# A change to a kernel

A Trainium2 kernel in raw Bass. Each change is traced through the code before it is run; then its result is given, and at the end why.

## The inputs

The reference program's inputs, by name, type and shape:

~~~text
x: float32 [4, 256, 128]
ctx_768: float32 [4, 512, 96]
g_xattn: float32 [2]
g_ffn: float32 [2]
L0_xattn_Wq: float32 [128, 128]
L0_xattn_bq: float32 [128]
L0_xattn_Wk: float32 [96, 128]
L0_xattn_bk: float32 [128]
L0_xattn_Wv: float32 [96, 128]
L0_xattn_bv: float32 [128]
L0_ffn_w_gate: float32 [352, 128]
L0_ffn_w_up: float32 [352, 128]
L0_ffn_w_down: float32 [128, 352]
L1_xattn_Wq: float32 [128, 128]
L1_xattn_bq: float32 [128]
L1_xattn_Wk: float32 [96, 128]
L1_xattn_bk: float32 [128]
L1_xattn_Wv: float32 [96, 128]
L1_xattn_bv: float32 [128]
L1_xattn_W1: float32 [128, 256]
L1_xattn_b1: float32 [256]
L1_xattn_W2: float32 [256, 128]
L1_xattn_b2: float32 [128]
L1_ffn_Wr: float32 [128, 8]
L1_ffn_W1: float32 [8, 128, 512]
L1_ffn_b1: float32 [8, 512]
L1_ffn_W2: float32 [8, 512, 128]
L1_ffn_b2: float32 [8, 128]
~~~

## The kernel

This version passes the check below. Parts that the changes do not touch are left out, as marked.

~~~python
from contextlib import ExitStack
import concourse.bass as bass
from concourse import mybir
ALU = mybir.AluOpType
ACT = mybir.ActivationFunctionType
AX_X = mybir.AxisListType.X
F32 = mybir.dt.float32
BF16 = mybir.dt.bfloat16
I32 = mybir.dt.int32
U32 = mybir.dt.uint32
P = 128
B, LQ, D = 4, 256, 128
LK, DT = 512, 96
NT = LQ // P
NC = LK // P
H, DH = 16, 8
HG, NG = 4, 4
FI = 352
QB = 16
E, F = 8, 512
# ... lines 21 to 27 left out
STACK = len(Q_PARTS) * DH
ROWS = STACK + 3
PAY = 2 * D + 4
# ... lines 31 to 43 stand in the diff
    STEPS += [(_o + 8, f"n_split{_g}"), (_o + 10, f"nT{_g}"), (_o + 11, f"n_move{_g}")]
    STEPS += [(_o + 13 + i, f"e{_g}_{i}") for i in range(8)] + [(_o + 22, f"values{_g}")]
STEPS += [(BACK + 26, "x2b"), (BACK + 15, "live"),
# ... lines 47 to 55 left out
class Steps:
    def __init__(self, sem, names):
        self.sem, self.names, self.made = sem, names, 0
        self.at = {n: i + 1 for i, n in enumerate(names)}
        assert len(self.at) == len(names)
    def step(self, b, name):
        self.made += 1
        assert self.made == b * len(self.names) + self.at[name], (b, name, self.made)
        return self.sem, 1
# ... lines 65 to 83 stand in the diff
UNITS = [f"e{g}_{i}" for g in range(NG) for i in range(8)]
T_PE = ["oT0", "oT1", "outT", "w1", "w2", "dT", "logit", "rank"]
T_DVE = (["orc0", "o0", "orc1", "o1", "x3"] + ln_names("d")
# ... lines 87 to 93 stand in the diff
        def sb(name, shape, dt=F32):
            return ctx.enter_context(nc.sbuf_tensor(name, shape, dt))
        def pb(name, shape, dt=F32):
            return ctx.enter_context(nc.psum_tensor(name, shape, dt))
        def sem(name):
            return ctx.enter_context(nc.semaphore(name))
# ... lines 100 to 105 left out
        ones = sb("ones", [P, P])
# ... lines 107 to 115 left out
        gains = sb("gains", [P, 4])
        wq0 = sb("wq0", [P, P])
        wk0 = sb("wk0", [DT + 1, P])
        wv0 = sb("wv0", [DT + 1, P])
        wq1 = sb("wq1", [P, P])
        wk1 = sb("wk1", [DT + 1, P])
        wv1 = sb("wv1", [DT + 1, P])
        bq = sb("bq", [P, 1])
        bqs = sb("bqs", [P, 2])
# ... lines 125 to 129 left out
        NQW = 6 * D + FI
# ... lines 131 to 137 left out
        x_in = sb("x_in", [P, B * LQ])
        ctxT = sb("ctxT", [DT + 1, LK])
        k0T = sb("k0T", [P, LK])
        k1T = sb("k1T", [P, LK])
        k1r = sb("k1r", [P, LK])
        k1p = sb("k1p", [P, 3 * LK], BF16)
        v0 = sb("v0", [P, NC * D])
        v_ring = sb("v_ring", [P, 3 * NC * D])
        v_live = sb("v_live", [P, NC * H * 32])
        stat = sb("stat", [P, 4 * NT * 6])
        mv = sb("mv", [P, 4 * NT * 2])
        ve = sb("ve", [P, 4 * NT])
        rstd = sb("rstd", [P, 4 * NT])
        ln_a = sb("ln_a", [P, LQ])
        ln_b = sb("ln_b", [P, LQ])
        ln_c = sb("ln_c", [P, LQ])
# ... lines 154 to 161 left out
        x1_ring = sb("x1_ring", [P, 2 * LQ])
# ... lines 163 to 173 left out
        xqT = sb("xqT", [P, LQ])
# ... lines 175 to 179 left out
        x2 = x_in
        q1T = sb("q1T", [P, LQ])
        q1r = sb("q1r", [P, LQ])
        q1p = sb("q1p", [P, 3 * LQ], BF16)
# ... lines 184 to 189 left out
        pT = sb("pT", [P, 2 * HG * NC * LQ])
        qw_in, w_norm, w_exp, w_add = (pT[:, i * NQW:(i + 1) * NQW] for i in range(4))
# ... lines 192 to 197 left out
        w_amax, w_scale, w_bump, w_inv = (room(NQW // QB) for _ in range(4))
        wq1_in, wk1_in = room(D), room(D)[0:DT + 1]
        bq1_in, bq1_row = room(D)[0:1], room(D)[0:1]
        b12, b12r = room(F + D)[0:E], room(F + D)[0:E]
# ... lines 202 to 209 left out
        pay = sb("pay", [P, NT * PAY])
# ... lines 211 to 245 left out
        tg = sb("tg", [P, 4])
# ... lines 247 to 251 left out
        psB = pb("psB", [P, 2 * 512])
        psC = pb("psC", [P, 512])
        psD = pb("psD", [P, 512])
        psG = pb("psG", [P, 512])
        psX = pb("psX", [P, 512])
        ape, aact = Steps(sem("a_pe"), A_PE), Steps(sem("a_act"), A_ACT)
# ... lines 258 to 264 stand in the diff
        scoresT, probs = Steps(sem("scoresT_ready"), UNITS), Steps(sem("probs_ready"), UNITS)
        values, ou_ready = Steps(sem("values_ready"), GROUPS), Steps(sem("ou_ready"), GROUPS)
        x2b_ready, live = Steps(sem("x2b_ready"), ["x2b"]), Steps(sem("v_live_ready"), ["live"])
        tpe, tact = Steps(sem("tail_pe"), T_PE), Steps(sem("tail_act"), T_ACT)
        tdve, tpool = Steps(sem("tail_dve"), T_DVE), Steps(sem("tail_pool"), T_POOL)
        ctx_loaded, x_loaded, x_rest_loaded = sem("ctx_loaded"), sem("x_loaded"), sem("x_rest_loaded")
        wk_loaded, wv_loaded, wq_loaded, w1_loaded, w_loaded = (sem("wk_loaded"), sem("wv_loaded"), sem("wq_loaded"),
                                                                sem("w1_loaded"), sem("w_loaded"))
        qw_loaded, ew_loaded, b12_loaded = sem("qw_loaded"), sem("ew_loaded"), sem("b12_loaded")
        g_loaded, b_rows_loaded = sem("g_loaded"), sem("b_rows_loaded")
        ones_done, consts = sem("ones_done"), sem("consts")
        kp_stored, qp_stored = sem("kp_stored"), sem("qp_stored")
        qk_loaded = [sem(f"qk_loaded{g}") for g in range(NG)]
        ks_ones, pad_ready, v_pad = sem("ks_ones"), sem("pad_ready"), sem("v_pad")
        nm_loaded = [sem(f"nm_loaded{g}") for g in range(NG)]
        table_cleared, ids_scattered, rows_stored = sem("table_cleared"), sem("ids_scattered"), sem("rows_stored")
        set_dve, set_act, set_pe = sem("set_dve"), sem("set_act"), sem("set_pe")
        w_dve, bias_dve, tg_ready, perm_ready, bq1_ready, bqs_ready = (sem("w_dve"), sem("bias_dve"), sem("tg_ready"),
                                                                       sem("perm_ready"), sem("bq1_ready"),
                                                                       sem("bqs_ready"))
# ... lines 285 to 305 left out
        def load_parts(sp, b, dst, dram, g, w):
            n = len(Q_PARTS)
            src = dram[b * n * P:(b + 1) * n * P, :].rearrange("(r h) m -> r h m", h=H)[:, g * HG:(g + 1) * HG, :]
            sp.dma_start(r3(dst[0:STACK, g * HG * w:(g + 1) * HG * w], HG), src).then_inc(qk_loaded[g], 16)
        @block.sync
        def _(sp):
            def load(dst, src, loaded):
                if len(src.shape) == 1:
                    src = src.rearrange("(a d) -> a d", a=1) if dst.shape[0] == 1 else src.rearrange("(d a) -> d a", a=1)
                sp.dma_start(dst, src).then_inc(loaded, 16)
# ... lines 316 to 331 stand in the diff
            load(ff_b1[:, 0:1], a["L1_xattn_b1"][0:P], w_loaded)
            load(ff_b1[:, 1:2], a["L1_xattn_b1"][P:2 * P], w_loaded)
            load(ff_w2[:, :, :], a["L1_xattn_W2"].rearrange("(c p) d -> p c d", p=P), w_loaded)
# ... lines 335 to 339 left out
            def ctxT(b):
                if 0 < b < B - 1:
                    sp.wait_ge(*ape.after(b, "ctxT"))
                    load_ctx(sp, b + 1)
            def k1_store(b):
                sp.wait_ge(*k1_parts.after(b, "k1c"))
# ... lines 346 to 352 stand in the diff
                def f(b):
                    if g == 0:
                        sp.wait_ge(kp_stored, 48 * (b + 1))
                        sp.wait_ge(qp_stored, 48 * (b + 1))
# ... lines 357 to 393 left out
        def mm(o, l, r, start=True, stop=True, **k):
            return nc.tensor.matmul(o, l, r, start=start, stop=stop, **k)
        def transposes(o, i, n, w=P):
            for c in range(n):
                last = nc.tensor.transpose(o[:, c * P:(c + 1) * P], i[:, c * w:(c + 1) * w], ident[:, :])
            return last
        def pe_steps(pe):
            s = {}
            def step(name):
                return lambda f: s.__setitem__(name, f)
            @step("ctxT")
            def _(b):
                pe.wait_ge(ctx_loaded, 16 * b + 16)
                if b:
                    pe.wait_ge(*adve.after(b - 1, "x11"))
                for c in range(NC):
# ... lines 410 to 436 stand in the diff
                if b == 0:
                    pe.wait_ge(wq_loaded, 32)
                pe.wait_ge(*aact.after(b, "aT"))
                mm(psD[:, 0:LQ], wq0[:, :], lnT[:, :]).then_inc(*ape.step(b, "q0"))
            for t in range(NT):
                @step(f"s{t}")
                def _(b, t=t):
                    pe.wait_ge(*(aact.after(b, "q0") if t == 0 else adve.after(b, "x10")))
                    mm(psD[:, :], q0T[:, t * P:(t + 1) * P], k0T[:, :]).then_inc(*ape.step(b, f"s{t}"))
                @step(f"pT{t}")
                def _(b, t=t):
                    pe.wait_ge(*aact.after(b, f"p{t}"))
# ... lines 449 to 454 stand in the diff
                    last.then_inc(*ape.step(b, f"pv{t}"))
            @step("w_turn")
            def _(b):
# ... lines 458 to 462 left out
                for c in range(3):
                    w = min(P, FI - c * P)
                    last = nc.tensor.transpose(psB[0:w, c * P:(c + 1) * P], w_add[:, 6 * D + c * P:6 * D + c * P + w],
                                               ident[:, :])
                last.then_inc(set_pe, 1)
            @step("xqT")
            def _(b):
                if b:
                    pe.wait_ge(*bact.after(b - 1, "q1"))
                pe.wait_ge(*apool.after(b, "xq_out"))
                transposes(psG, xq, NT).then_inc(*bpe.step(b, "xqT"))
            for t in range(NT):
                @step(f"gate{t}")
                def _(b, t=t):
                    if b == 0 and t == 0:
                        pe.wait_ge(set_act, 3)
                    pe.wait_ge(*(bact.after(b, "xqT") if t == 0 else bdve.after(b, "h0")))
                    mm(psG[:, 0:FI], xqT[:, t * P:(t + 1) * P], guT[:, 0:FI]).then_inc(*bpe.step(b, f"gate{t}"))
                @step(f"up{t}")
                def _(b, t=t):
                    pe.wait_ge(*bdve.after(b, f"u{t}"))
                    mm(psG[:, 0:FI], xqT[:, t * P:(t + 1) * P], guT[:, FI:2 * FI]).then_inc(*bpe.step(b, f"up{t}"))
                @step(f"hqT{t}")
                def _(b, t=t):
                    pe.wait_ge(*(bpool.after(b, "hq_out") if t == 0 else bdve.after(b, "x20")))
                    for c in range(3):
                        w = min(P, FI - c * P)
                        last = nc.tensor.transpose(psG[0:w, c * P:(c + 1) * P],
# ... lines 491 to 493 left out
                def _(b, t=t):
                    pe.wait_ge(*bact.after(b, f"hqT{t}"))
                    for c in range(3):
                        w = min(P, FI - c * P)
                        last = mm(psG[:, 0:D], hqT[0:w, c * P:(c + 1) * P], downT[0:w, c * D:(c + 1) * D], c == 0, c == 2)
# ... lines 499 to 505 stand in the diff
                pe.wait_ge(*bact.after(b, "cT"))
                mm(psG[:, 0:LQ], wq1[:, :], lnT[:, :]).then_inc(*bpe.step(b, "q1"))
            for g in range(NG):
# ... lines 509 to 555 left out
                def _(b, g=g):
# ... lines 557 to 565 left out
                    for c in range(NC):
                        for j in range(HG):
                            v = v_live[:, (c * H + HG * g + j) * 32:(c * H + HG * g + j + 1) * 32]
                            o = (((g % 2) * HG + j) * NC + c) * LQ
                            last = mm(psC[32 * j:32 * j + 32, 0:LQ], v, pT[:, o:o + LQ], c == 0, c == NC - 1,
                                      skip_group_check=True)
                    last.then_inc(*values.step(b, f"g{g}"))
            for t in range(NT):
                @step(f"oT{t}")
                def _(b, t=t):
                    if t:
                        pe.wait_ge(*tdve.after(b, "o0"))
                    else:
# ... lines 579 to 584 stand in the diff
                    last.then_inc(*tpe.step(b, f"oT{t}"))
            @step("outT")
            def _(b):
                pe.wait_ge(*tdve.after(b, "o1"))
                transposes(psX, o1, NT).then_inc(*tpe.step(b, "outT"))
            @step("w1")
            def _(b):
# ... lines 592 to 594 left out
                for c in range(2):
                    last = mm(psX[:, c * LQ:(c + 1) * LQ], ff_w1[:, c * D:(c + 1) * D], oT[:, :])
                last.then_inc(*tpe.step(b, "w1"))
            @step("w2")
            def _(b):
                pe.wait_ge(*tact.after(b, "h1"))
                for t in range(NT):
                    for c in range(2):
                        last = mm(psX[:, t * D:(t + 1) * D], hT[:, c * LQ + t * P:c * LQ + (t + 1) * P], ff_w2[:, c, :],
                                  c == 0, c == 1)
# ... lines 605 to 611 stand in the diff
            @step("logit")
            def _(b):
                pe.wait_ge(*tact.after(b, "dT"))
                for t in range(NT):
                    last = mm(psX[:, t * E:(t + 1) * E], dT[:, t * P:(t + 1) * P], wr[:, :])
                last.then_inc(*tpe.step(b, "logit"))
            @step("rank")
            def _(b):
# ... lines 620 to 623 left out
                for half in range(2):
                    mm(psX[:, (2 + half) * E:(3 + half) * E], onesb[:, :], onehot[:, 0:E], True, False)
                    last = mm(psX[:, (2 + half) * E:(3 + half) * E], onesb[:, :], onehot[:, E:2 * E], False, True)
# ... lines 627 to 660 left out
        def _(pe):
            pe.wait_ge(consts, 2)
            s = pe_steps(pe)
            v1_step = s["v1"]
            def v1(b):
                if b == 0:
                    pe.wait_ge(consts, CONSTS)
                    pe.wait_ge(perm_ready, 3)
                    mm(psB[:, 0:1], bq1_row, ones[0:1, 0:1]).then_inc(bq1_ready, 1)
                v1_step(b)
            s["v1"] = v1
            walk(s)
            pe.wait_ge(ew_loaded, 32)
# ... lines 674 to 683 left out
        def act_steps(act):
# ... lines 685 to 703 stand in the diff
                nc.scalar.copy(lnT[:, :], psD[:, 0:LQ]).then_inc(*aact.step(b, "aT"))
            @step("q0")
# ... lines 706 to 712 stand in the diff
                @step(f"s{t}")
                def _(b, t=t):
                    act.wait_ge(*adve.after(b, f"mx{t}"))
                    act.wait_ge(*ape.after(b, f"s{t}"))
                    nc.scalar.activation(p0[:, :], psD[:, :], ACT.Exp, bias=nmx0[:, t:t + 1],
                                         accum_out=sum0[:, t:t + 1]).then_inc(*aact.step(b, f"p{t}"))
                @step(f"pT{t}")
                def _(b, t=t):
                    act.wait_ge(*ape.after(b, f"pT{t}"))
                    nc.scalar.copy(p0T[:, :], psD[:, :]).then_inc(*aact.step(b, f"pT{t}"))
                @step(f"gate{t}")
                def _(b, t=t):
                    act.wait_ge(*bpe.after(b, f"gate{t}"))
                    nc.scalar.activation(th[:, :], psG[:, 0:FI], ACT.Tanh, scale=0.5).then_inc(*bact.step(b, f"th{t}"))
                @step(f"hqT{t}")
                def _(b, t=t):
                    act.wait_ge(*bpe.after(b, f"hqT{t}"))
                    nc.scalar.copy(hqT[:, 0:2 * P], psG[:, 0:2 * P])
                    nc.scalar.copy(hqT[0:FI - 2 * P, 2 * P:3 * P],
                                   psG[0:FI - 2 * P, 2 * P:3 * P]).then_inc(*bact.step(b, f"hqT{t}"))
# ... lines 733 to 744 left out
            def _(b):
                act.wait_ge(*bpe.after(b, "xqT"))
                nc.scalar.copy(xqT[:, :], psG[:, 0:LQ]).then_inc(*bact.step(b, "xqT"))
            @step("cT")
            def _(b):
                act.wait_ge(*bpe.after(b, "cT"))
                nc.scalar.copy(lnT[:, :], psG[:, 0:LQ]).then_inc(*bact.step(b, "cT"))
# ... lines 752 to 761 stand in the diff
                    def _(b, g=g, i=i):
# ... lines 763 to 781 left out
            def _(b):
                act.wait_ge(*tpe.after(b, "outT"))
                nc.scalar.copy(oT[:, :], psX[:, 0:LQ]).then_inc(*tact.step(b, "outT"))
            @step("w1")
            def _(b):
                act.wait_ge(*tpe.after(b, "w1"))
                for c in range(2):
                    nc.scalar.activation(hT[:, c * LQ:(c + 1) * LQ], psX[:, c * LQ:(c + 1) * LQ], ACT.Relu,
                                         bias=ff_b1[:, c:c + 1]).then_inc(*tact.step(b, f"h{c}"))
            @step("dT")
            def _(b):
                act.wait_ge(*tpe.after(b, "dT"))
                nc.scalar.copy(dT[:, :], psX[:, 0:LQ]).then_inc(*tact.step(b, "dT"))
            @step("route")
            def _(b):
                act.wait_ge(*tdve.after(b, "lsub"))
                nc.scalar.activation(lexp[:, :], lsub[:, :], ACT.Exp).then_inc(*tact.step(b, "lexp"))
# ... lines 799 to 804 left out
        def _(act):
            def load(dst, src, loaded):
# ... lines 807 to 838 stand in the diff
            with act.Fori(1, TILES // RING) as i:
                for u in range(RING):
                    act_tile(act, i, u)
        def dve_stat(dve, b, steps, p, src, n):
            for t in range(NT):
                o = (n * NT + t) * 6
                nc.vector.bn_stats(stat[:, o:o + 6], src(t)).then_inc(*steps.step(b, f"{p}_stat{t}"))
            for t in range(NT):
# ... lines 847 to 858 stand in the diff
                i.then_inc(*steps.step(b, f"{p}_{x}"))
            done(nc.vector.tensor_reduce(q_amax[:, 0:nb], src.rearrange("p (n i) -> p n i", i=QB), AX_X, ALU.max,
                                         apply_absolute_value=True), "amax")
            dve.wait_ge(*steps.after(b, f"{p}_amax"))
            done(nc.vector.tensor_scalar(q_scale[:, 0:nb], q_amax[:, 0:nb], 1.0 / 6.0, 1e-12, ALU.mult, ALU.max), "scale")
# ... lines 864 to 879 left out
        def dve_steps(dve):
            s = {}
            def step(name):
                return lambda f: s.__setitem__(name, f)
            def x(b, t):
                return x_in[:, b * LQ + t * P:b * LQ + (t + 1) * P]
            def x1(b, t):
                return x1_ring[:, (b % 2) * LQ + t * P:(b % 2) * LQ + (t + 1) * P]
            @step("a_stat")
            def _(b):
# ... lines 890 to 900 stand in the diff
                    dve.wait_ge(*ape.after(b, f"s{t}"))
                    nc.vector.tensor_reduce(nmx0[:, t:t + 1], psD[:, :], AX_X, ALU.max,
                                            negate=True).then_inc(*adve.step(b, f"mx{t}"))
# ... lines 904 to 917 left out
                def _(b, t=t):
                    dve.wait_ge(*bact.after(b, f"th{t}"))
                    nc.vector.scalar_tensor_tensor(u[:, :], th[:, :], 1.0, psG[:, 0:FI], ALU.add,
                                                   ALU.mult).then_inc(*bdve.step(b, f"u{t}"))
                @step(f"up{t}")
                def _(b, t=t):
                    dve.wait_ge(*bdve.after(b, f"u{t}"))
                    dve.wait_ge(*bpe.after(b, f"up{t}"))
                    nc.vector.scalar_tensor_tensor(hid[:, t * FI:(t + 1) * FI], u[:, :], 0.5, psG[:, 0:FI],
                                                   ALU.mult, ALU.mult).then_inc(*bdve.step(b, f"h{t}"))
                @step(f"down{t}")
                def _(b, t=t):
                    dve.wait_ge(*bpe.after(b, f"down{t}"))
                    nc.vector.scalar_tensor_tensor(x2[:, b * LQ + t * P:b * LQ + (t + 1) * P], psG[:, 0:D], tg[:, 2:3],
                                                   x1(b, t), ALU.mult, ALU.add).then_inc(*bdve.step(b, f"x2{t}"))
                @step(f"oT{t}")
                def _(b, t=t):
# ... lines 935 to 939 left out
                    nc.vector.tensor_tensor(r3(o1[:, t * D:(t + 1) * D], H), o[:, :, 0:DH],
                                            wide(orc[:, t * H:(t + 1) * H], DH), ALU.mult).then_inc(*tdve.step(b, f"o{t}"))
            @step("b_stat")
# ... lines 943 to 954 stand in the diff
                dve_quant_round(dve, b, adve, apool, "xq", LQ)
            @step("hq_scale")
            def _(b):
                dve.wait_ge(*bdve.after(b, "h1"))
                dve_quant_scale(dve, b, bdve, "hq", hid[:, :], NH)
            @step("hq_round")
            def _(b):
                dve_quant_round(dve, b, bdve, bpool, "hq", NH)
            @step("c_stat")
# ... lines 964 to 973 stand in the diff
                dve.wait_ge(w_dve, w_n[0])
            w_n = [0]
            w3 = qw_in.rearrange("p (n i) -> p n i", i=QB)
# ... lines 977 to 986 left out
            def _(b):
                if b:
                    return
                w_step(nc.vector.reciprocal(w_inv, w_bump))
                w_step(nc.vector.tensor_tensor(w_norm.rearrange("p (n i) -> p n i", i=QB), w3, wide(w_inv, QB), ALU.mult))
# ... lines 992 to 1037 left out
            pv = r3(pay[:, :], NT)
# ... lines 1039 to 1043 left out
            def _(b):
# ... lines 1045 to 1048 left out
                done(nc.vector.scalar_tensor_tensor(pv[:, :, D:2 * D], r3(psX[:, 0:LQ], NT), tg[:, 1:2],
                                                    r3(x2b[:, :], NT), ALU.mult, ALU.add), b, "x3")
# ... lines 1051 to 1060 stand in the diff
                done(nc.vector.tensor_reduce(lmx[:, :], lg, AX_X, ALU.max), b, "lmx")
                done(nc.vector.tensor_tensor(r3(leq[:, :], NT), lg, wide(lmx[:, :], E), ALU.is_ge), b, "leq")
# ... lines 1063 to 1104 left out
        def _(dve):
            dve.memset(pay[:, :], 0.0)
            dve.memset(ones_rows[:, :], 1.0).then_inc(ones_done, 1)
            nc.vector.memset(ctxT[DT:DT + 1, :], 1.0).then_inc(v_pad, 1)
            nc.vector.memset(v_live[:, :], 0.0).then_inc(v_pad, 1)
# ... lines 1110 to 1128 stand in the diff
                pn[0] += 1
# ... lines 1130 to 1163 left out
        def pool_rstd(pool, b, p, n, steps, dsteps):
# ... lines 1165 to 1169 left out
            nc.gpsimd.tensor_tensor(ve[:, o:o + NT].rearrange("p (t c) -> p t c", c=1), m[:, :, 1:2],
                                    eps_t[:, :].rearrange("p (t c) -> p t c", c=1),
                                    ALU.add).then_inc(*steps.step(b, f"{p}_ve"))
# ... lines 1173 to 1178 stand in the diff
            nc.gpsimd.tensor_tensor(rest, src, parts[0], ALU.subtract).then_inc(*steps.step(b, f"{p}r"))
            pool.wait_ge(*steps.after(b, f"{p}r"))
            nc.gpsimd.tensor_copy(parts[1], rest).then_inc(*steps.step(b, f"{p}b"))
# ... lines 1182 to 1188 left out
        def pool_out(pool, b, steps, dsteps, p, dst, n):
            pool.wait_ge(*dsteps.after(b, f"{p}_sub"))
            nc.gpsimd.tensor_tensor(dst.rearrange("p (n i) -> p n i", i=QB),
                                    q_sub[:, 0:n].rearrange("p (n i) -> p n i", i=QB), wide(q_scale[:, 0:n // QB], QB),
                                    ALU.mult).then_inc(*steps.step(b, f"{p}_out"))
        def pool_steps(pool):
# ... lines 1195 to 1212 stand in the diff
            @step("xq_round")
            def _(b):
                pool_out(pool, b, apool, adve, "xq", xq[:, :], LQ)
            @step("hq_scale")
            def _(b):
                pool_norm(pool, b, bpool, bdve, "hq", hid[:, :], NH)
            @step("hq_round")
            def _(b):
                pool_out(pool, b, bpool, bdve, "hq", hq[:, :], NH)
# ... lines 1222 to 1234 stand in the diff
                    m = r3(nmx[:, g * NT * HG:(g + 1) * NT * HG], NT)
# ... lines 1236 to 1239 left out
                        pool.wait_ge(*turned.after(b - 1, f"g{g}"))
# ... lines 1241 to 1247 stand in the diff
                    pool.wait_ge(v_pad, 3)
                nc.gpsimd.tensor_copy(v_live[:, :].rearrange("p (n e) -> p n e", e=32)[:, :, 0:DH],
                                      v_ring[:, (b % 3) * NC * D:(b % 3 + 1) * NC * D].rearrange(
                                          "p (n e) -> p n e", e=DH)).then_inc(*live.step(b, "live"))
            @step("x2b")
            def _(b):
# ... lines 1254 to 1258 left out
                nc.gpsimd.tensor_tensor(r3(x2b[:, :], NT), r3(x2[:, b * LQ:(b + 1) * LQ], NT),
                                        ff_b2g[:, :].rearrange("p (o d) -> p o d", o=1).broadcast_to([P, NT, D]),
                                        ALU.add).then_inc(*x2b_ready.step(b, "x2b"))
# ... lines 1262 to 1267 stand in the diff
                    pool.wait_ge(ids_scattered, 16 * NT * b)
                nc.gpsimd.tensor_copy(token_now[:, :], token_id[:, b * NT:(b + 1) * NT]).then_inc(*tpool.step(b, "tokens"))
# ... lines 1270 to 1352 left out
~~~

## The check

Each version is built for the chip and then run in the instruction-level simulator with its race detector on. The run must end, and the outputs must be finite and agree with the reference within bounds. A version can fail by a data race, a semaphore race, a deadlock, NaN or inf, wrong values, a read of memory that it has not written, or a refusal by the build. The simulator fills memory that was never written with NaN and refuses most reads of bytes that still belong to an earlier tile.

## Change 1, to the kernel above

~~~diff
--- before.py
+++ after.py
@@ -31,13 +31,14 @@
 PERIOD = 32
 BACK = 72
 TAIL = BACK + 48
-STEPS = [(-11, "ctxT"), (-9, "k0"), (-7, "k1"), (-6, "k1_split"), (-5, "v0"), (-3, "v1"), (-2, "k1_store"),
-         (0, "a_stat"), (1, "a_ln"), (2, "w_scale"), (3, "aT"), (5, "q0"), (6, "w_norm"), (8, "s0"), (9, "w_magic"),
-         (11, "pT0"), (12, "w_round"), (13, "pv0"), (15, "s1"), (18, "pT1"), (20, "pv1"), (21, "w_turn"),
+STEPS = [(-3, "ctxT"), (-1, "k0"),
+         (0, "a_stat"), (1, "a_ln"), (3, "aT"), (4, "w_scale"), (5, "q0"), (6, "w_norm"), (8, "s0"), (9, "w_magic"),
+         (10, "v0"), (11, "pT0"), (12, "w_round"), (13, "pv0"), (14, "k1"), (15, "s1"), (16, "k1_rest"), (17, "v1"),
+         (18, "pT1"), (19, "k1_mid"), (20, "pv1"), (21, "w_turn"), (22, "k1_last"), (27, "k1_store"),
          (22, "b_stat"), (23, "b_ln"), (24, "xq_scale"), (26, "xq_round"), (28, "xqT"), (29, "b12"),
          (30, "gate0"), (32, "up0"), (34, "gate1"), (36, "up1"), (38, "hq_scale"), (41, "hq_round"),
          (45, "hqT0"), (47, "down0"), (49, "hqT1"), (51, "down1"), (53, "c_stat"), (55, "c_ln"), (56, "cT"), (58, "q1"),
-         (59, "q1_split"), (63, "q1_store")]
+         (59, "q1_rest"), (60, "q1_mid"), (61, "q1_last"), (63, "q1_store")]
 for _g in range(NG):
     _o = BACK + 8 * _g
     STEPS += [(_o - 6, f"load{_g}")] + [(_o + i, f"s{_g}_{i}") for i in range(8)]
@@ -65,19 +66,22 @@
     def after(self, b, name):
         return self.sem, b * len(self.names) + self.at[name]
 def ln_names(p):
-    return [f"{p}_stat0", f"{p}_stat1", f"{p}_mv0", f"{p}_mv1", f"{p}_ln0", f"{p}_ln1"]
+    return [f"{p}_stat0", f"{p}_stat1", f"{p}_mv0", f"{p}_mv1"]
+def apply_names(p):
+    return [f"{p}_ve", f"{p}_rs", f"{p}_ln0", f"{p}_ln1"]
 def quant_names(p):
     return [f"{p}_amax", f"{p}_scale", f"{p}_bump", f"{p}_inv", f"{p}_exp", f"{p}_magic", f"{p}_add", f"{p}_sub"]
-A_PE = ["ctxT", "k0", "k1", "v0", "v1", "aT", "q0"] + [f"{n}{t}" for t in range(NT) for n in ("s", "pT", "pv")]
-A_ACT = ["ctxT", "k0", "k1", "v0", "v1", "aT", "q0"] + [f"{n}{t}" for t in range(NT) for n in ("p", "pT")]
+A_PE = ["ctxT", "k0", "aT", "q0"] + [f"{n}{t}" for t in range(NT) for n in ("s", "pT", "pv")]
+A_ACT = ["ctxT", "k0", "aT", "q0"] + [f"{n}{t}" for t in range(NT) for n in ("p", "pT")]
+KV = ["v0", "k1", "v1"]
 A_DVE = (ln_names("a") + [f"{n}{t}" for t in range(NT) for n in ("mx", "rs", "rt", "x1")] + ln_names("b")
          + quant_names("xq"))
-A_POOL = ["a_ve", "a_rs", "b_ve", "b_rs", "xq_norm", "xq_out"]
-K1_SPLIT = ["k1a", "k1r", "k1b", "k1c"]
+A_POOL = apply_names("a") + apply_names("b") + ["xq_norm", "xq_out"]
+K_PARTS_MADE, Q_PARTS_MADE = ["k1r", "k1c"], ["q1r", "q1c"]
 B_PE = ["xqT", "gate0", "up0", "gate1", "up1", "hqT0", "down0", "hqT1", "down1", "cT", "q1"]
-B_ACT = ["xqT", "th0", "th1", "hqT0", "hqT1", "cT", "q1"]
+B_ACT = ["xqT", "th0", "th1", "hqT0", "hqT1", "cT", "q1", "q1a"]
 B_DVE = ([f"{n}{t}" for t in range(NT) for n in ("u", "h")] + quant_names("hq") + ["x20", "x21"] + ln_names("c"))
-B_POOL = ["hq_norm", "hq_out", "c_ve", "c_rs", "q1a", "q1r", "q1b", "q1c"]
+B_POOL = ["hq_norm", "hq_out"] + apply_names("c")
 SCORES = [f"s{g}_{i}" for g in range(NG) for i in range(8)]
 GROUPS = [f"g{g}" for g in range(NG)]
 SPLITS = [f"n{g}_{x}" for g in range(NG) for x in "arbc"]
@@ -87,7 +91,7 @@
          + ["lmx", "leq", "lrank", "lfirst", "onehot", "lsub", "lsum", "pmax", "gate", "pos", "pick", "dest", "desti",
             "count"])
 T_ACT = ["outT", "h0", "h1", "dT", "lexp"]
-T_POOL = ["d_ve", "d_rs", "tokens"]
+T_POOL = apply_names("d") + ["tokens"]
 def flamingo_kernel(nc, a):
     out = a["out"]
     with ExitStack() as ctx:
@@ -258,7 +262,9 @@
         adve, apool = Steps(sem("a_dve"), A_DVE), Steps(sem("a_pool"), A_POOL)
         bpe, bact = Steps(sem("b_pe"), B_PE), Steps(sem("b_act"), B_ACT)
         bdve, bpool = Steps(sem("b_dve"), B_DVE), Steps(sem("b_pool"), B_POOL)
-        k1_parts = Steps(sem("k1_parts_ready"), K1_SPLIT)
+        kv_pe, kv_act = Steps(sem("kv_pe"), KV), Steps(sem("kv_act"), ["v0", "k1", "k1a", "v1"])
+        k1_parts, k1_mid = Steps(sem("k1_parts_made"), K_PARTS_MADE), Steps(sem("k1_mid_made"), ["k1b"])
+        q1_parts, q1_mid = Steps(sem("q1_parts_made"), Q_PARTS_MADE), Steps(sem("q1_mid_made"), ["q1b"])
         scores, maxima = Steps(sem("scores_ready"), SCORES), Steps(sem("maxima_ready"), SCORES)
         splits, turned = Steps(sem("maxima_split"), SPLITS), Steps(sem("maxima_turned"), GROUPS)
         copied = Steps(sem("maxima_copied"), GROUPS)
@@ -316,16 +322,30 @@
             load_ctx(sp, 0)
             load(wk0[0:DT, :], a["L0_xattn_Wk"], wk_loaded)
             load(wk0[DT:DT + 1, :], a["L0_xattn_bk"], wk_loaded)
+            load(bq[:, 0:1], a["L0_xattn_bq"], wq_loaded)
+            load(wv0[0:DT, :], a["L0_xattn_Wv"], wv_loaded)
+            load(wv0[DT:DT + 1, :], a["L0_xattn_bv"], wv_loaded)
+            sp.wait_ge(pad_ready, 1)
+            for w, col in ((a["L0_ffn_w_gate"], 0), (a["L0_ffn_w_up"], FI)):
+                r = 0
+                while r < FI:
+                    n = min(FI - r, P - (col + r) % P)
+                    q, j = (col + r) % P, (col + r) // P
+                    load(qw_in[q:q + n, j * D:(j + 1) * D], w[r:r + n, :], qw_loaded)
+                    r += n
+            load(qw_in[:, 6 * D:NQW], a["L0_ffn_w_down"], qw_loaded)
+            load(gains[:, 0:2], a["g_xattn"].partition_broadcast(P), g_loaded)
+            load(gains[:, 2:4], a["g_ffn"].partition_broadcast(P), g_loaded)
             load(wk1_in[0:DT, :], a["L1_xattn_Wk"], w1_loaded)
             load(wk1_in[DT:DT + 1, :], a["L1_xattn_bk"], w1_loaded)
             load(wq1_in, a["L1_xattn_Wq"], w1_loaded)
             load(bq1_in, a["L1_xattn_bq"], w1_loaded)
-            load(wv0[0:DT, :], a["L0_xattn_Wv"], wv_loaded)
-            load(wv0[DT:DT + 1, :], a["L0_xattn_bv"], wv_loaded)
             load(wv1[0:DT, :], a["L1_xattn_Wv"], wv_loaded)
             load(wv1[DT:DT + 1, :], a["L1_xattn_bv"], wv_loaded)
             sp.wait_ge(*ape.after(0, "ctxT"))
             load_ctx(sp, 1)
+            load(b12[:, 0:F], a["L1_ffn_b1"], b12_loaded)
+            load(b12[:, F:F + D], a["L1_ffn_b2"], b12_loaded)
             load(r3(x_in[:, LQ:B * LQ], (B - 1) * NT), a["x"][1:B].rearrange("b (t p) d -> p (b t) d", p=P),
                  x_rest_loaded)
             load(ff_w1[:, :], a["L1_xattn_W1"], w_loaded)
@@ -346,7 +366,7 @@
                 p = r3(k1p[:, :], 3)
                 store_parts(sp, b, k_parts, (p, p[:, 0:2, :], p[:, 0:1, :]), LK, kp_stored)
             def q1_store(b):
-                sp.wait_ge(*bpool.after(b, "q1c"))
+                sp.wait_ge(*q1_parts.after(b, "q1c"))
                 p = r3(q1p[:, :], 3)
                 store_parts(sp, b, q_parts, (p, p[:, 1:3, :], p[:, 2:3, :]), LQ, qp_stored)
             def load_group(g):
@@ -410,27 +430,35 @@
                     last = nc.tensor.transpose(psD[0:DT, c * P:(c + 1) * P],
                                                ctx_in[:, c * DT:(c + 1) * DT], ident[:, :])
                 last.then_inc(*ape.step(b, "ctxT"))
-            for name, prev, w in (("k0", "ctxT", wk0), ("k1", "k0", wk1)):
+            @step("k0")
+            def _(b):
+                if b == 0:
+                    pe.wait_ge(wk_loaded, 32)
+                    pe.wait_ge(v_pad, 1)
+                pe.wait_ge(*aact.after(b, "ctxT"))
+                mm(psD[:, :], wk0[:, :], ctxT[:, :]).then_inc(*ape.step(b, "k0"))
+            @step("k1")
+            def _(b):
+                if b == 0:
+                    pe.wait_ge(perm_ready, 2)
+                pe.wait_ge(*kv_act.after(b, "v0"))
+                mm(psX[:, :], wk1[:, :], ctxT[:, :]).then_inc(*kv_pe.step(b, "k1"))
+            for name, w in (("v0", wv0), ("v1", wv1)):
                 @step(name)
-                def _(b, name=name, prev=prev, w=w):
-                    if b == 0:
-                        pe.wait_ge(*((wk_loaded, 32) if name == "k0" else (perm_ready, 2)))
-                        pe.wait_ge(v_pad, 1)
-                    pe.wait_ge(*aact.after(b, prev))
-                    mm(psD[:, :], w[:, :], ctxT[:, :]).then_inc(*ape.step(b, name))
-            for name, prev, w in (("v0", "k1", wv0), ("v1", "v0", wv1)):
-                @step(name)
-                def _(b, name=name, prev=prev, w=w):
+                def _(b, name=name, w=w):
                     if b == 0:
                         pe.wait_ge(wv_loaded, 64)
-                    pe.wait_ge(*aact.after(b, prev))
+                    if name == "v1":
+                        pe.wait_ge(*kv_act.after(b, "k1a"))
+                    elif b:
+                        pe.wait_ge(*kv_act.after(b - 1, "v1"))
                     for c in range(NC):
-                        last = mm(psD[:, c * D:(c + 1) * D], ctxT[:, c * P:(c + 1) * P], w[:, :])
-                    last.then_inc(*ape.step(b, name))
+                        last = mm(psX[:, c * D:(c + 1) * D], ctxT[:, c * P:(c + 1) * P], w[:, :])
+                    last.then_inc(*kv_pe.step(b, name))
             @step("aT")
             def _(b):
-                pe.wait_ge(*aact.after(b, "v1"))
-                pe.wait_ge(*adve.after(b, "a_ln1"))
+                pe.wait_ge(*aact.after(b, "k0"))
+                pe.wait_ge(*apool.after(b, "a_ln1"))
                 transposes(psD, ln_a, NT).then_inc(*ape.step(b, "aT"))
             @step("q0")
             def _(b):
@@ -449,6 +477,8 @@
                     transposes(psD, p0, NC).then_inc(*ape.step(b, f"pT{t}"))
                 @step(f"pv{t}")
                 def _(b, t=t):
+                    if t == 0:
+                        pe.wait_ge(*kv_act.after(b, "v0"))
                     pe.wait_ge(*aact.after(b, f"pT{t}"))
                     for c in range(NC):
                         last = mm(psD[:, 0:D], p0T[:, c * P:(c + 1) * P], v0[:, c * D:(c + 1) * D], c == 0, c == NC - 1)
@@ -499,7 +529,7 @@
                     last.then_inc(*bpe.step(b, f"down{t}"))
             @step("cT")
             def _(b):
-                pe.wait_ge(*bdve.after(b, "c_ln1"))
+                pe.wait_ge(*bpool.after(b, "c_ln1"))
                 transposes(psG, ln_c, NT).then_inc(*bpe.step(b, "cT"))
             @step("q1")
             def _(b):
@@ -579,6 +609,8 @@
                         pe.wait_ge(*ou_ready.after(b, "g3"))
                         if b:
                             pe.wait_ge(*tdve.after(b - 1, "count"))
+                        else:
+                            pe.wait_ge(*kv_act.after(B - 1, "v1"))
                     for g in range(NG):
                         last = nc.tensor.transpose(psX[:, g * P:(g + 1) * P],
                                                    ou[:, g * LQ + t * P:g * LQ + (t + 1) * P], ident[:, :])
@@ -605,7 +637,7 @@
                 last.then_inc(*tpe.step(b, "w2"))
             @step("dT")
             def _(b):
-                pe.wait_ge(*tdve.after(b, "d_ln1"))
+                pe.wait_ge(*tpool.after(b, "d_ln1"))
                 for t in range(NT):
                     last = nc.tensor.transpose(psX[:, t * P:(t + 1) * P], pay[:, t * PAY:t * PAY + D], ident[:, :])
                 last.then_inc(*tpe.step(b, "dT"))
@@ -685,19 +717,42 @@
             s = {}
             def step(name):
                 return lambda f: s.__setitem__(name, f)
-            for name, dst in (("ctxT", ctxT[0:DT, :]), ("k0", k0T[:, :]), ("k1", k1T[:, :]), ("v0", v0[:, :])):
+            for name, dst in (("ctxT", ctxT[0:DT, :]), ("k0", k0T[:, :])):
                 @step(name)
                 def _(b, name=name, dst=dst):
                     act.wait_ge(*ape.after(b, name))
-                    if name == "k1" and b:
-                        act.wait_ge(*k1_parts.after(b - 1, "k1r"))
+                    if name == "ctxT" and b:
+                        act.wait_ge(*kv_pe.after(b - 1, "v1"))
                     nc.scalar.copy(dst, psD[0:dst.shape[0], :]).then_inc(*aact.step(b, name))
+            @step("v0")
+            def _(b):
+                act.wait_ge(*kv_pe.after(b, "v0"))
+                if b:
+                    act.wait_ge(*ape.after(b - 1, "pv1"))
+                nc.scalar.copy(v0[:, :], psX[:, :]).then_inc(*kv_act.step(b, "v0"))
+            @step("k1")
+            def _(b):
+                act.wait_ge(*kv_pe.after(b, "k1"))
+                if b:
+                    act.wait_ge(*k1_parts.after(b - 1, "k1r"))
+                    act.wait_ge(kp_stored, 48 * b)
+                nc.scalar.copy(k1T[:, :], psX[:, :]).then_inc(*kv_act.step(b, "k1"))
+                nc.scalar.copy(k1p[:, 0:LK], psX[:, :]).then_inc(*kv_act.step(b, "k1a"))
+            @step("k1_mid")
+            def _(b):
+                act.wait_ge(*k1_parts.after(b, "k1r"))
+                nc.scalar.copy(k1p[:, LK:2 * LK], k1r[:, :]).then_inc(*k1_mid.step(b, "k1b"))
+            @step("q1_mid")
+            def _(b):
+                act.wait_ge(*q1_parts.after(b, "q1r"))
+                nc.scalar.copy(q1p[:, LQ:2 * LQ], q1r[:, :]).then_inc(*q1_mid.step(b, "q1b"))
             @step("v1")
             def _(b):
-                act.wait_ge(*ape.after(b, "v1"))
+                act.wait_ge(*kv_pe.after(b, "v1"))
                 if b >= 3:
                     act.wait_ge(*live.after(b - 3, "live"))
-                nc.scalar.copy(v_ring[:, (b % 3) * NC * D:(b % 3 + 1) * NC * D], psD[:, :]).then_inc(*aact.step(b, "v1"))
+                nc.scalar.copy(v_ring[:, (b % 3) * NC * D:(b % 3 + 1) * NC * D],
+                               psX[:, :]).then_inc(*kv_act.step(b, "v1"))
             @step("aT")
             def _(b):
                 act.wait_ge(*ape.after(b, "aT"))
@@ -706,7 +761,7 @@
             def _(b):
                 act.wait_ge(*ape.after(b, "q0"))
                 if b == 0:
-                    act.wait_ge(bqs_ready, 2)
+                    act.wait_ge(bqs_ready, 1)
                 nc.scalar.activation(q0T[:, :], psD[:, 0:LQ], ACT.Identity, bias=bqs[:, 0:1],
                                      scale=float(D) ** -0.5).then_inc(*aact.step(b, "q0"))
             for t in range(NT):
@@ -752,10 +807,14 @@
             @step("q1")
             def _(b):
                 act.wait_ge(*bpe.after(b, "q1"))
-                if b:
-                    act.wait_ge(*bpool.after(b - 1, "q1r"))
-                nc.scalar.activation(q1T[:, :], psG[:, 0:LQ], ACT.Identity, bias=bqs[:, 1:2],
-                                     scale=float(DH) ** -0.5).then_inc(*bact.step(b, "q1"))
+                if b == 0:
+                    act.wait_ge(bqs_ready, 2)
+                if b:
+                    act.wait_ge(*q1_parts.after(b - 1, "q1r"))
+                    act.wait_ge(qp_stored, 48 * b)
+                for dst, name in ((q1T[:, :], "q1"), (q1p[:, 2 * LQ:3 * LQ], "q1a")):
+                    nc.scalar.activation(dst, psG[:, 0:LQ], ACT.Identity, bias=bqs[:, 1:2],
+                                         scale=float(DH) ** -0.5).then_inc(*bact.step(b, name))
             for g in range(NG):
                 for i in range(8):
                     @step(f"e{g}_{i}")
@@ -807,32 +866,19 @@
                 act.dma_start(dst, src).then_inc(loaded, 16)
             load(r3(x_in[:, 0:LQ], NT), a["x"][0].rearrange("(t p) d -> p t d", p=P), x_loaded)
             load(wq0[:, :], a["L0_xattn_Wq"], wq_loaded)
-            load(bq[:, 0:1], a["L0_xattn_bq"].rearrange("(d a) -> d a", a=1), wq_loaded)
-            load(gains[:, 0:2], a["g_xattn"].partition_broadcast(P), g_loaded)
-            load(gains[:, 2:4], a["g_ffn"].partition_broadcast(P), g_loaded)
-            act.wait_ge(pad_ready, 1)
-            for w, col in ((a["L0_ffn_w_gate"], 0), (a["L0_ffn_w_up"], FI)):
-                r = 0
-                while r < FI:
-                    n = min(FI - r, P - (col + r) % P)
-                    q, j = (col + r) % P, (col + r) // P
-                    load(qw_in[q:q + n, j * D:(j + 1) * D], w[r:r + n, :], qw_loaded)
-                    r += n
-            load(qw_in[:, 6 * D:NQW], a["L0_ffn_w_down"], qw_loaded)
-            load(b12[:, 0:F], a["L1_ffn_b1"], b12_loaded)
-            load(b12[:, F:F + D], a["L1_ffn_b2"], b12_loaded)
-            act.wait_ge(g_loaded, 32)
-            nc.scalar.activation(tg[:, :], gains[:, :], ACT.Tanh).then_inc(tg_ready, 1)
             s = act_steps(act)
-            k1_step = s["k1"]
-            def k0(b):
+            v0_step = s["v0"]
+            def v0_and_constants(b):
+                if b == 0:
+                    act.wait_ge(g_loaded, 32)
+                    nc.scalar.activation(tg[:, :], gains[:, :], ACT.Tanh).then_inc(tg_ready, 1)
+                v0_step(b)
                 if b == 0:
                     act.wait_ge(w1_loaded, 64)
                     for dst, src in ((wk1[:, :], wk1_in), (wq1[:, :], wq1_in), (bq1_row, bq1_in)):
                         nc.scalar.copy(dst.rearrange("p (d h) -> p d h", h=H),
                                        src.rearrange("p (h d) -> p d h", h=H)).then_inc(perm_ready, 1)
-            k0_step = s["k0"]
-            s["k0"] = lambda b: (k0_step(b), k0(b))
+            s["v0"] = v0_and_constants
             walk(s)
             for u in range(RING):
                 act_tile(act, 0, u)
@@ -847,12 +893,6 @@
                 o = (n * NT + t)
                 dve.wait_ge(*steps.after(b, f"{p}_stat{t}"))
                 nc.vector.bn_aggr(mv[:, 2 * o:2 * o + 2], stat[:, 6 * o:6 * o + 6]).then_inc(*steps.step(b, f"{p}_mv{t}"))
-        def dve_ln(dve, b, steps, pool, p, src, dst, n):
-            dve.wait_ge(*pool.after(b, f"{p}_rs"))
-            for t in range(NT):
-                o = n * NT + t
-                nc.vector.tensor_scalar(dst(t), src(t), mv[:, 2 * o:2 * o + 1], rstd[:, o:o + 1],
-                                        ALU.subtract, ALU.mult).then_inc(*steps.step(b, f"{p}_ln{t}"))
         def dve_quant_scale(dve, b, steps, p, src, n):
             nb = n // QB
             def done(i, x):
@@ -890,11 +930,6 @@
                 if b < 2:
                     dve.wait_ge(x_loaded if b == 0 else x_rest_loaded, 16)
                 dve_stat(dve, b, adve, "a", lambda t: x(b, t), 0)
-            @step("a_ln")
-            def _(b):
-                if b:
-                    dve.wait_ge(*ape.after(b - 1, "aT"))
-                dve_ln(dve, b, adve, apool, "a", lambda t: x(b, t), lambda t: ln_a[:, t * P:(t + 1) * P], 0)
             for t in range(NT):
                 @step(f"s{t}")
                 def _(b, t=t):
@@ -943,12 +978,9 @@
             def _(b):
                 dve.wait_ge(*adve.after(b, "x11"))
                 dve_stat(dve, b, adve, "b", lambda t: x1(b, t), 1)
-            @step("b_ln")
-            def _(b):
-                dve_ln(dve, b, adve, apool, "b", lambda t: x1(b, t), lambda t: ln_b[:, t * P:(t + 1) * P], 1)
             @step("xq_scale")
             def _(b):
-                dve.wait_ge(*adve.after(b, "b_ln1"))
+                dve.wait_ge(*apool.after(b, "b_ln1"))
                 dve_quant_scale(dve, b, adve, "xq", ln_b[:, :], LQ)
             @step("xq_round")
             def _(b):
@@ -964,10 +996,6 @@
             def _(b):
                 dve.wait_ge(*bdve.after(b, "x21"))
                 dve_stat(dve, b, bdve, "c", lambda t: x2[:, b * LQ + t * P:b * LQ + (t + 1) * P], 2)
-            @step("c_ln")
-            def _(b):
-                dve_ln(dve, b, bdve, bpool, "c", lambda t: x2[:, b * LQ + t * P:b * LQ + (t + 1) * P],
-                       lambda t: ln_c[:, t * P:(t + 1) * P], 2)
             def w_step(i):
                 i.then_inc(w_dve, 1)
                 w_n[0] += 1
@@ -1051,10 +1079,6 @@
             @step("d_stat")
             def _(b):
                 dve_stat(dve, b, tdve, "d", lambda t: pay[:, t * PAY + D:t * PAY + 2 * D], 3)
-            @step("d_ln")
-            def _(b):
-                dve_ln(dve, b, tdve, tpool, "d", lambda t: pay[:, t * PAY + D:t * PAY + 2 * D],
-                       lambda t: pay[:, t * PAY:t * PAY + D], 3)
             @step("logit")
             def _(b):
                 dve.wait_ge(*tpe.after(b, "logit"))
@@ -1110,19 +1134,21 @@
             dve.wait_ge(v_pad, 2)
             nc.vector.memset(v_live[:, :].rearrange("p (n e) -> p n e", e=32)[:, :, DH:DH + 1], 1.0).then_inc(v_pad, 1)
             s = dve_steps(dve)
-            a_stat, a_ln, logit = s["a_stat"], s["a_ln"], s["logit"]
-            def first_a_ln(b):
-                a_ln(b)
+            def constants(b):
                 if b == 0:
                     dve.wait_ge(wq_loaded, 32)
                     nc.vector.tensor_scalar(bqs[:, 0:1], bq[:, 0:1], float(D) ** -0.5, None,
                                             ALU.mult).then_inc(bqs_ready, 1)
+            def b12(b):
+                b12_step(b)
+                if b == 0:
                     dve.wait_ge(bq1_ready, 1)
                     nc.vector.tensor_scalar(bqs[:, 1:2], psB[:, 0:1], float(DH) ** -0.5, None,
                                             ALU.mult).then_inc(bqs_ready, 1)
                     dve.wait_ge(consts, CONSTS)
                     nc.vector.tensor_copy(count[:, :], region_base[:, :]).then_inc(set_dve, 1)
-            s["a_ln"] = first_a_ln
+            b12_step = s["b12"]
+            s["a_ln"], s["b12"] = constants, b12
             walk(s)
             pn = [0]
             def plan(i):
@@ -1173,6 +1199,12 @@
             pool.wait_ge(*steps.after(b, f"{p}_ve"))
             nc.gpsimd.tensor_tensor(rstd[:, o:o + NT], ve[:, o:o + NT], neg_half[:, :],
                                     ALU.pow).then_inc(*steps.step(b, f"{p}_rs"))
+        def pool_ln(pool, b, p, n, src, dst, steps):
+            pool.wait_ge(*steps.after(b, f"{p}_rs"))
+            for t in range(NT):
+                o = n * NT + t
+                nc.gpsimd.tensor_scalar(dst(t), src(t), mv[:, 2 * o:2 * o + 1], rstd[:, o:o + 1],
+                                        ALU.subtract, ALU.mult).then_inc(*steps.step(b, f"{p}_ln{t}"))
         def pool_split(pool, b, steps, p, src, rest, parts):
             nc.gpsimd.tensor_copy(parts[0], src).then_inc(*steps.step(b, f"{p}a"))
             pool.wait_ge(*steps.after(b, f"{p}a"))
@@ -1195,18 +1227,38 @@
             s = {}
             def step(name):
                 return lambda f: s.__setitem__(name, f)
-            @step("k1_split")
-            def _(b):
-                pool.wait_ge(*aact.after(b, "k1"))
-                if b:
-                    pool.wait_ge(kp_stored, 48 * b)
-                pool_split(pool, b, k1_parts, "k1", k1T[:, :], k1r[:, :], [k1p[:, i * LK:(i + 1) * LK] for i in range(3)])
+            def tile(x, o=0):
+                return lambda t: x[:, o + t * P:o + (t + 1) * P]
+            @step("k1_rest")
+            def _(b):
+                pool.wait_ge(*kv_act.after(b, "k1a"))
+                nc.gpsimd.tensor_tensor(k1r[:, :], k1T[:, :], k1p[:, 0:LK],
+                                        ALU.subtract).then_inc(*k1_parts.step(b, "k1r"))
+            @step("k1_last")
+            def _(b):
+                pool.wait_ge(*k1_mid.after(b, "k1b"))
+                nc.gpsimd.tensor_tensor(k1p[:, 2 * LK:3 * LK], k1r[:, :], k1p[:, LK:2 * LK],
+                                        ALU.subtract).then_inc(*k1_parts.step(b, "k1c"))
+            @step("q1_rest")
+            def _(b):
+                pool.wait_ge(*bact.after(b, "q1a"))
+                nc.gpsimd.tensor_tensor(q1r[:, :], q1T[:, :], q1p[:, 2 * LQ:3 * LQ],
+                                        ALU.subtract).then_inc(*q1_parts.step(b, "q1r"))
+            @step("q1_last")
+            def _(b):
+                pool.wait_ge(*q1_mid.after(b, "q1b"))
+                nc.gpsimd.tensor_tensor(q1p[:, 0:LQ], q1r[:, :], q1p[:, LQ:2 * LQ],
+                                        ALU.subtract).then_inc(*q1_parts.step(b, "q1c"))
             @step("a_stat")
             def _(b):
                 pool_rstd(pool, b, "a", 0, apool, adve)
+                if b:
+                    pool.wait_ge(*ape.after(b - 1, "aT"))
+                pool_ln(pool, b, "a", 0, tile(x_in, b * LQ), tile(ln_a), apool)
             @step("b_stat")
             def _(b):
                 pool_rstd(pool, b, "b", 1, apool, adve)
+                pool_ln(pool, b, "b", 1, tile(x1_ring, (b % 2) * LQ), tile(ln_b), apool)
             @step("xq_scale")
             def _(b):
                 pool_norm(pool, b, apool, adve, "xq", ln_b[:, :], LQ)
@@ -1222,13 +1274,7 @@
             @step("c_stat")
             def _(b):
                 pool_rstd(pool, b, "c", 2, bpool, bdve)
-            @step("q1_split")
-            def _(b):
-                pool.wait_ge(*bact.after(b, "q1"))
-                if b:
-                    pool.wait_ge(qp_stored, 48 * b)
-                pool_split(pool, b, bpool, "q1", q1T[:, :], q1r[:, :],
-                           [q1p[:, i * LQ:(i + 1) * LQ] for i in (2, 1, 0)])
+                pool_ln(pool, b, "c", 2, tile(x2, b * LQ), tile(ln_c), bpool)
             for g in range(NG):
                 @step(f"n_split{g}")
                 def _(b, g=g):
@@ -1241,7 +1287,7 @@
                     pool_split(pool, b, splits, f"n{g}_", m, r, [p[:, i] for i in range(3)])
             @step("live")
             def _(b):
-                pool.wait_ge(*aact.after(b, "v1"))
+                pool.wait_ge(*kv_act.after(b, "v1"))
                 if b:
                     pool.wait_ge(*values.after(b - 1, "g3"))
                 else:
@@ -1262,6 +1308,8 @@
             @step("d_stat")
             def _(b):
                 pool_rstd(pool, b, "d", 3, tpool, tdve)
+                pool_ln(pool, b, "d", 3, lambda t: pay[:, t * PAY + D:t * PAY + 2 * D],
+                        lambda t: pay[:, t * PAY:t * PAY + D], tpool)
             @step("logit")
             def _(b):
                 if b:
~~~

### Trace

1. The hunks, in order.
- `STEPS`: `ctxT` and `k0` move to -3 and -1; `v0`, `k1`, `v1` move to 10, 14, 17; `k1_split` and `q1_split` become rest/mid/last; `w_scale` moves from 2 to 4. `w_turn` stays at 21 and `b12` at 29.
- Names: LN apply steps go to Pool; new `KV`, `K_PARTS_MADE`, `Q_PARTS_MADE`; `q1a` joins `B_ACT`.
- Semaphores: `kv_pe`, `kv_act`, `k1_parts`, `k1_mid`, `q1_parts`, `q1_mid`.
- SP takes over the loads of `bq`, `qw_in`, `gains`, `b12`.
- PE: `k1`, `v0`, `v1` move from psD to psX; `aT`, `cT`, `dT` wait on Pool; `pv0` gains a wait on `v0`; `oT0` waits on the last `v1`.
- ACT: copies from psX, bf16 first parts, `k1_mid`, `q1_mid`; `q0` waits `bqs_ready` 1 rather than 2; `q1` waits 2; `tg` and the permutations move into `v0`.
- DVE: LN apply removed; the `bqs[:, 1:2]` read of psB moves from `a_ln` (1) to `b12` (29).
- Pool: `pool_ln`, and the remainders of the splits.

2. Does the psX ring order its three users? PE `v0(b)` waits `kv_act.after(b - 1, "v1")`; ACT then copies psX. PE `k1` waits `kv_act.after(b, "v0")`, and PE `v1` waits `k1a`, the second ACT read. The sequence per batch is 4: v0=1, k1=2, k1a=3, v1=4; for b=3, 13 to 16. Each PE write follows the last ACT read. The tail's first printed psX write, `oT0` at b=0, waits `kv_act.after(B - 1, "v1")` = 16. Closed for the printed users. Some lines are left out, so other psX users may not be shown.

3. Is `ctxT` in SBUF overwritten early? ACT `ctxT` for b>0 waits `kv_pe.after(b - 1, "v1")`, its last reader in PE order; `k0(b-1)` precedes on PE, whose matmuls complete in program order by the Trainium skill's PSUM page. `v0` is guarded by `ape.after(b - 1, "pv1")`. The ring of `v_ring` keeps its `live` wait. Closed.

4. The k1 parts. ACT at `k1` waits `k1r` of b-1 and `kp_stored` 48*b, then writes k1T and `k1p[:, 0:LK]`. Pool waits `k1a` and writes k1r; ACT waits `k1r` and writes the middle; Pool waits `k1b` and writes the last; SP waits `k1c` before the store. Is k1r rewritten under `k1_mid`'s read? Pool `k1_rest(b)` follows `k1_last(b-1)`, which waited `k1b`. Q parts mirror this with `qp_stored` and reversed slots. Operands are all SBUF for Pool, so legal. Closed.

5. Does moving LN apply to Pool lose an order? `ln_a`: Pool waits `ape.after(b - 1, "aT")`. `mv` rewritten by DVE for batch b: DVE `s0(b-1)` waited PE `s0`, behind `aT`, behind `a_ln1`. `ln_b`: read by DVE amax, and Pool `xq_norm` follows in the same round with cross waits. `ln_c`: DVE `x2` of b waits PE `down`, issued after `cT(b-1)`, and Pool's c statistics wait on DVE. Each closes by a chain.

6. Can the startup block? ACT `v0` at 10 waits `g_loaded` 32 and `w1_loaded` 64; SP issues these after only `pad_ready`, formerly an ACT wait; its incrementer is not printed. DVE `constants` waits `wq_loaded` 32, one load from ACT and one from SP. ACT `q0` needs only `bqs_ready` 1, made there. PE `v1` at 17 waits `perm_ready` 3, made in ACT `v0`. ACT `q1` at 58 waits 2, made at `b12`. DVE reaches `b12` through the xq steps, and nothing printed there waits on `q1`. No cycle is found.

7. Now psB in batch 0. PE `v1` at b=0 does `mm(psB[:, 0:1], bq1_row, ones[0:1, 0:1]).then_inc(bq1_ready, 1)`, at 17. DVE reads it in `b12`, at 29:
`dve.wait_ge(bq1_ready, 1)` then `nc.vector.tensor_scalar(bqs[:, 1:2], psB[:, 0:1], ...)`.
PE `w_turn` sits between, at 21. Its printed lines write `psB[0:w, c * P:(c + 1) * P]` for c=0..2, with w=128, 128, 96. For c=0 that is psB columns 0 to 127 on all partitions, so column 0 holding bq1 is overwritten.

8. Does anything hold `w_turn` until the DVE read? The removed order was this: DVE read psB in `a_ln` (1), incremented `bqs_ready` to 2, and ACT `q0` waited for 2, so PE `s0`, `pv0`, `pv1` and then `w_turn` came after the read. Now `act.wait_ge(bqs_ready, 1)` is met by the `bq` scaling alone. The next printed wait for 2 is in ACT `q1` at 58, which comes after `w_turn`. On PE, issue order puts `w_turn` after `pv1` at 20 and before `xqT` at 28.

9. Could a DVE increment seen by `w_turn` come after the read? DVE walks `w_round` at 12, the b and xq steps at 22 to 26, then `b12` at 29. A wait of PE on the weight results made at step 12 would be for work earlier than the read. The weight work that feeds `w_add` is all at steps 4 to 12. Lines 458-462 are left out, but the change does not touch them, and the old order needed no `bqs_ready` wait there. Nothing printed orders the read before the overwrite.

10. Could the opposite order be enforced, making it only a wrong value? DVE's printed wait is `bq1_ready`, met before `w_turn`. The body of `b12_step` is left out. DVE's chain up to 29 goes through x11, `b_ln1` and xq, none printed as waiting for `set_pe`. So write and read are unordered in both directions: PE writes and DVE reads the same bank, quadrants and bytes. By the Trainium skill's PSUM page such a pairing is a collision, and no arbitration covers it. In time the overwrite likely comes first, so the second bias column would also be wrong, but the missing order is met at batch 0 before any output exists.

11. The remaining place: tail `d_ln` on Pool writes `pay[:, t*PAY : t*PAY+D]` after `d_stat`, which follows `x3`; PE `dT` waits `d_ln1`. No new fault there.

12. Weighing: the psX and k1 reworkings close by their waits. The moved DVE read of `psB[:, 0:1]` lost the order that `bqs_ready` 2 gave against `w_turn`. The forecast is a data race on psB, with wrong values as the second possibility should a left-out wait order the read after the overwrite.

Verdict before the run: it fails with a data race (chance of passing: 8 in 100).

### Result

The version failed with a data race.

~~~text
PsumBankConflict: PSUM bank conflict (core 0): DVE READ(psB) and the earlier PE WRITE(psB) both use PSUM bank 2, partitions 0-31, and nothing orders them: the earlier instruction is PE instruction #45 and engine DVE is only synchronized with PE instructions through #36.
Prior Instruction I-357 :  PE Matmult out=[dt.float32@psB_set+256:[[1024, 96], [1, 128]]] in=[dt.float32@ident_set:[[128, 128], [1, 128]], dt.float32@pT_set+4384:[[8192, 128], [1, 96]]] start_tensor_calc=True stop_tensor_calc=True is_transpose=True tile_size=(128, 128) tile_position=(0, 0)  update:S[set_pe]++1
Current Instruction I-3360 : DVE TensorScalarPtr wait:S[bq1_ready]>=1 out=[dt.float32@bqs_set+1:[[2, 128], [1, 1]]] in=[dt.float32@psB_set:[[1024, 128], [1, 1]], 0.3535533905932738] op0=AluOpType.mult reverse0=False op1=AluOpType.bypass reverse1=False apply_transpose=False is_tensor_scalar_addr=False is_scalar_tensor_tensor=False is_tensor_tensor_scan=False negate_second_output=False  update:S[bqs_ready]++1
~~~

## Trying a fix

Steps 7 to 9 of the trace found this fault. The PE write at psB_set+256 over 96 partitions is the last transpose of `w_turn` (c=2, #45, `set_pe`); the DVE read is of psB column 0. DVE is synchronized only through PE #36, so nothing orders the two on bank 2.

~~~diff
--- before.py
+++ after.py
@@ -486,4 +486,6 @@
             @step("w_turn")
             def _(b):
+                if b == 0:
+                    pe.wait_ge(bqs_ready, 2)
                 if b:
                     return
@@ -1140,14 +1142,17 @@
                     nc.vector.tensor_scalar(bqs[:, 0:1], bq[:, 0:1], float(D) ** -0.5, None,
                                             ALU.mult).then_inc(bqs_ready, 1)
-            def b12(b):
-                b12_step(b)
+            def s1(b):
+                s1_step(b)
                 if b == 0:
                     dve.wait_ge(bq1_ready, 1)
                     nc.vector.tensor_scalar(bqs[:, 1:2], psB[:, 0:1], float(DH) ** -0.5, None,
                                             ALU.mult).then_inc(bqs_ready, 1)
+            def b12(b):
+                b12_step(b)
+                if b == 0:
                     dve.wait_ge(consts, CONSTS)
                     nc.vector.tensor_copy(count[:, :], region_base[:, :]).then_inc(set_dve, 1)
-            b12_step = s["b12"]
-            s["a_ln"], s["b12"] = constants, b12
+            s1_step, b12_step = s["s1"], s["b12"]
+            s["a_ln"], s["s1"], s["b12"] = constants, s1, b12
             walk(s)
             pn = [0]
~~~

DVE now reads psB after its `s1` body, and `w_turn` waits for `bqs_ready` 2. PE issues `v1` at 17, before `pT1` and `w_turn`, and needs only `k1a` and constants, so DVE's wait for `bq1_ready` closes no printed cycle. The second increment follows ACT's counted wait in `q0` through PE `s0`. The main risk is another fault hidden in the moved work, since several psX and startup lines are left out. Chance of passing: 82 in 100.

The patched version failed with a data race.

~~~text
PsumBankConflict: PSUM bank conflict (core 0): PE WRITE(psG) and the earlier Activation READ(psG) both use PSUM bank 6, partitions 0-31, and nothing orders them: the earlier instruction is Activation instruction #46 and engine PE is only synchronized with Activation instructions through #45. Two engines may not access one 2048-byte PSUM bank within the same 32-partition quadrant at the same time, reads included and whether or not their bytes overlap (here partitions 0-127 on Activation and 0-127 on PE): the bank is one single-ported RAM per partition and the hardware does not arbitrate. On trn2 the NEFF runs to completion and NRT reports TRAINIUM_NC_ERROR_TYPE_PSUM_COLLISION (NRT_EXEC_COMPLETED_WITH_ERR, code 1004), a colliding read can return corrupted data and a colliding Activation or DVE write is mostly dropped; measured for every pairing of a PE write, an Activation read or write and a DVE read or write in one block, clean across quadrants and across banks. Order the two with a semaphore wait, or put them on different banks. (neuron-cc's scheduler fences such pairs, in a pass co
~~~

### A second try, on top of the first

The psB fault is gone; this is a separate fault that it hid. The message pairs a PE write of psG with Activation read #46, while PE knows Activation only through #45. The change made `q1` in ACT a loop of two activations that both read `psG[:, 0:LQ]`: the first increments to `q1`, the second to `q1a`. PE's next printed write of psG is the transpose in `xqT` of the following batch, at 60 against `q1` at 58. Its line `pe.wait_ge(*bact.after(b - 1, "q1"))` still names the first read, so #45 and #46 are likely this pair, and the write may meet the second read. The wait has to count the last read, `q1a`, the final name in `B_ACT`. The twin split in `k1` is already right: PE `v1` waits `k1a`. The other printed psG hand-overs wait on the last read's increment or are ordered after it by a chain of waits.

~~~diff
--- before.py
+++ after.py
@@ -501,5 +501,5 @@
             def _(b):
                 if b:
-                    pe.wait_ge(*bact.after(b - 1, "q1"))
+                    pe.wait_ge(*bact.after(b - 1, "q1a"))
                 pe.wait_ge(*apool.after(b, "xq_out"))
                 transposes(psG, xq, NT).then_inc(*bpe.step(b, "xqT"))
~~~

`xqT` of batch b then waits for 8b on `b_act` instead of 8b - 1, so both activations have left psG before PE writes it. The increment comes from the same ACT step, whose waits are for `q1r` and `qp_stored` of the batch before, so no new cycle arises. The remaining risk is a further fault in the moved psX work or the tail that neither run reached. Chance of passing: 84 in 100.

The patched version passed the check.

The run confirms both edits together; the patched version was not run on a chip. The first run shows the psB conflict gone, the second the psG one. The only line added before the second run is the wait for `q1a`, which bears out that #46 is the second read. The patch cures both faults and keeps the moved work. In batch 0, DVE now waits in `s1` for the matmul into `psB[:, 0:1]` that PE issues in `v1`, and `w_turn` waits for DVE's read.

"needs only `k1a` and constants" is false: PE `v1` in batch 0 also waits for `wv_loaded` 64 and `perm_ready` 3. The second try's list of the waits in ACT `q1` is incomplete: the step also waits for PE `q1` of its own batch, and in batch 0 for `bqs_ready` 2. PE issues that `q1` before the later `xqT`, and DVE makes the count of 2 in `s1`, so these close no cycle either.

## Why change 1 failed

The rule, from the Trainium skill's PSUM page: two engines' accesses to one bank and quadrant need an order, even at different columns. Before the change the count of 2 in ACT `q0` protected the read, since PE `s0` and then `w_turn` came after it.

psG follows the same rule: the next write has to be ordered after the last read, by its own wait or by a chain of waits. Before the change `q1` was ACT's single read there, so waiting for it was enough.

The fault is real on a chip: unordered accesses may collide, and if `w_turn` goes first, its c=0 transpose has replaced column 0 on all 128 partitions, giving a wrong `bqs[:, 1:2]` (not run).

The trace in hindsight. Steps 7 and 8 decided it: `w_turn` overwrites column 0, and `bqs_ready` 2 no longer holds it back. The result settles step 10's doubt: nothing orders the two.

Step 4's chains in SBUF hold for both sets of parts, but its "Closed" is too wide for the Q parts: no step checked who writes psG after the added read. PE `v1` waits `k1a`, ACT's second psX read, while PE `xqT` waited only `q1`, though ACT reads psG again for `q1a`. On Pool, `xq_round` of b (32b+26) precedes `q1_rest` of b-1 (32b+27), so `xq_out` gives no order either. The first try's run reported a race on psG, and the patched version, which waits for `q1a`, passed.

Step 9 guessed where the weight work ends; it and step 6's `pad_ready` rested on left-out lines.

To carry over. When a PSUM read is moved, or a wait count that protected it is lowered, list every access by another engine to the same bank and quadrants, and find the wait or chain of waits that still orders each against the read. When a second read of a PSUM bank is added, check that the next access by another engine is ordered after that second read, by its own wait or by a chain.
